# A change to a kernel

A Trainium2 kernel in raw Bass. Each change is traced through the code before it is run; then its result is given, and at the end why.

## The inputs

From the reference program:

~~~python
kernel_name = 'mk_xattn_seq_d2_seqx_r8_7dde93'
~~~

The reference program's inputs, by name, type and shape:

~~~text
x: float32 [32, 64, 256]
ctx_2048: float32 [32, 64, 256]
mask_1x1xSxS2_fc1: float32 [1, 1, 64, 64]
mask_Bx1xSxS2_ff1: float32 [32, 1, 64, 64]
L0_xattn_gamma: float32 [64]
L0_xattn_beta: float32 [64]
L0_xattn_Wq: float32 [512, 64]
L0_xattn_bq: float32 [512]
L0_xattn_Wkv: float32 [1024, 64]
L0_xattn_bkv: float32 [1024]
L0_xattn_Wo: float32 [64, 512]
L0_xattn_bo: float32 [64]
L1_xattn_ln1_s: float32 [256]
L1_xattn_ln1_b: float32 [256]
L1_xattn_w_qkv: float32 [256, 768]
L1_xattn_b_qkv: float32 [768]
L1_xattn_w_ao: float32 [256, 256]
L1_xattn_b_ao: float32 [256]
L1_xattn_ln2_s: float32 [256]
L1_xattn_ln2_b: float32 [256]
L1_xattn_w_q: float32 [256, 256]
L1_xattn_b_q: float32 [256]
L1_xattn_w_kv: float32 [256, 512]
L1_xattn_b_kv: float32 [512]
L1_xattn_w_co: float32 [256, 256]
L1_xattn_b_co: float32 [256]
L1_xattn_ln3_s: float32 [256]
L1_xattn_ln3_b: float32 [256]
L1_xattn_w1: float32 [256, 1024]
L1_xattn_b1: float32 [1024]
L1_xattn_w2: float32 [1024, 256]
L1_xattn_b2: float32 [256]
~~~

## The kernel

This version passes the check below. Parts that the changes do not touch are left out, as marked.

~~~python
from contextlib import ExitStack
import concourse.bass as bass
from concourse import mybir
F32 = mybir.dt.float32
F32R = mybir.dt.float32r
ALU = mybir.AluOpType
ACT = mybir.ActivationFunctionType
AX = mybir.AxisListType
P = 128
B, S, D = 32, 64, 256
NP = B // 2
H0, C0 = 8, 64
QT, KT = D // P, D // P
SCALE0 = float(C0) ** -0.5
# ... lines 15 to 17 left out
        self.idx, self.par, self.before = idx, par, before
# ... lines 19 to 41 left out
def layer0(nc, sb, psum, sem, block, x, ctx, gamma, beta, Wq, bq, Wkv, bkv, Wo, bo, x1, w_att):
    wq2 = sb("wq2", [C0, H0, 2, C0], F32)
    wk2 = sb("wk2", [C0, H0, 2, C0], F32)
    wv2 = sb("wv2", [C0, H0, 2, C0], F32)
    wo_nat = sb("wo_nat", [C0, H0 * C0], F32)
    wo2 = sb("wo2", [C0, H0, 2, C0], F32)
    bq_sb = sb("bq_sb", [C0, H0], F32)
    bv_sb = sb("bv_sb", [C0, H0], F32)
    gamma2 = sb("gamma2", [P, 1], F32)
    beta2 = sb("beta2", [P, 1], F32)
    bo2 = sb("bo2", [P, 1], F32)
    a_st = sb("a_st", [P, H0, P], F32R)
    qbias = sb("qbias", [P, H0], F32)
    wvo_hi = sb("wvo_hi", [P, H0 * C0], F32R)
    wvo_lo = sb("wvo_lo", [P, H0 * C0], F32R)
    obias = sb("obias", [P, 1], F32)
# ... lines 58 to 60 left out
    xd = sb("xd", [P, 2, 2, D], F32)
    cd = sb("cd", [P, 2, 2, D], F32)
    xp = sb("xp", [P, 2, D], F32)
    bnst = sb("bnst", [P, 2, 6], F32)
    mv = sb("mv", [P, 2, 2], F32)
    mvm = sb("mvm", [P, 2, 2], F32)
    dev = sb("dev", [P, 2], F32)
    dev2 = sb("dev2", [P, 2], F32)
    veps = sb("veps", [P, 2], F32)
    rstd = sb("rstd", [P, 2], F32)
    s1 = sb("s1", [P, 2], F32)
    ms1 = sb("ms1", [P, 2], F32)
    s2 = sb("s2", [P, 2], F32)
    xh = sb("xh", [P, 2, 2, D], F32R)
    xn = sb("xn", [P, 2, D], F32)
    xl = sb("xl", [P, 2, 2, D], F32R)
    cs = sb("cs", [P, 2, 2, D], F32R)
    c1 = sb("c1", [P, 2, 2, D], F32R)
    qh = sb("qh", [P, 2, H0, 2, D], F32R)
    ql = sb("ql", [P, 2, 2, H0, D], F32R)
    vw = sb("vw", [P, 2, 2, KT, H0, C0 + 1], F32)
    pt = sb("pt", [P, 2, KT, D], F32)
    nmax = sb("nmax", [P, 2, H0, QT], F32)
    nmaxt = sb("nmaxt", [H0 * QT, 2, P], F32R)
    rden = sb("rden", [P, 2, 2, QT], F32)
    yn = sb("yn", [P, 2, 4, 2, QT, C0], F32)
    ysum = sb("ysum", [P, 2, 4, QT, C0], F32)
    ot = sb("ot", [P, 2, QT, 2, C0], F32)
    T = [psum[:, 0], psum[:, 1]]
    M = [psum[:, 2], psum[:, 3]]
    J = [psum[:, 4], psum[:, 5]]
# ... lines 92 to 98 stand in the diff
    s_c = [sem("ctx_loaded0"), sem("ctx_loaded1")]
    s_xp = [sem("xres_loaded0"), sem("xres_loaded1")]
    s_bn, s_mv, s_st = sem("bn_done"), sem("row_stats"), sem("sample_stats")
    s_dev, s_dev2, s_veps = sem("dev_done"), sem("dev2_done"), sem("var_eps")
    s_aff, s_xh, s_xn, s_xl = sem("affine"), sem("x_high"), sem("x_norm"), sem("x_low")
    s_cs, s_c1, s_csl = sem("ctx_high"), sem("ctx_high_ones"), sem("ctx_low")
    s_q, s_qh, s_ql = sem("q_projected"), sem("q_high"), sem("q_low")
    s_s, s_max = sem("scores_for_max"), sem("max_taken")
    s_mt, s_mtc, s_row = sem("max_transposed"), sem("max_rounded"), [sem("max_row0"), sem("max_row1")]
    s_v, s_vw = sem("v_projected"), sem("v_copied")
    s_t, s_exp, s_pv = sem("scores"), sem("probs"), sem("weighted")
    s_rden, s_yn, s_ysum = sem("denominators"), sem("normalised"), sem("heads_summed")
    s_tick = sem("wait_carrier")
    s_ot, s_x1 = sem("out_transposed"), sem("x1_ready")
# ... lines 113 to 128 stand in the diff
                sp.dma_start(xd[half, p.par], x[bass.ds(p.idx * 2, 2)].rearrange("n c s -> c n s")
                             ).then_inc(s_x[p.par], 16)
            for copy in range(2):
                half = slice(64 * copy, 64 * copy + 64)
                sp.dma_start(cd[half, p.par], ctx[bass.ds(p.idx * 2, 2)].rearrange("n c s -> c n s")
                             ).then_inc(s_c[p.par], 16)
        def max_row(p, n):
            sp.wait_ge(s_mtc, p.idx * 2 + n + 1)
            sp.dma_start(ql[C0:C0 + 1, p.par, n].rearrange("a h (t q) -> a (h t) q", t=QT).bitcast(F32),
                         nmaxt[:, n].bitcast(F32)).then_inc(s_row[n], 16)
        def step(p):
            if exists(p, 0):
                max_row(p, 1)
                wait(sp, s_x1, p.idx - 1)
                sp.dma_start(xp[:, p.par], x[bass.ds(p.idx * 2, 2)].rearrange("n c s -> (n c) s")
                             ).then_inc(s_xp[p.par], 16)
            if exists(p, 3):
                p3 = p.next(3)
                wait(sp, s_xh, 2 * (p3.idx - 1))
                wait(sp, s_xl, p3.idx - 1)
                wait(sp, s_csl, p3.idx - 1)
                wait(sp, s_c1, p3.idx - 1)
                load(p3)
# ... lines 152 to 158 stand in the diff
    @block.gpsimd
    def _(pool):
        nc.gpsimd.memset(ident[:], 0.0).then_inc(s_const, 1)
        nc.gpsimd.memset(mean64[:], 1.0 / C0).then_inc(s_const, 1)
        nc.gpsimd.memset(neghalf[:], -0.5).then_inc(s_const, 1)
        nc.gpsimd.memset(vw[:, :, :, :, :, C0:C0 + 1], 1.0).then_inc(s_const, 1)
# ... lines 165 to 172 stand in the diff
            wait(pool, s_xn, 2 * p.idx)
            wait(pool, s_xl, p.idx)
            nc.gpsimd.tensor_tensor(rstd[:], veps[:], neghalf[:], ALU.pow).then_inc(s_aff, 1)
            pool.wait_ge(s_aff, 4 * p.idx + 1)
            nc.gpsimd.tensor_tensor(s1[:], rstd[:], gamma2[:].broadcast_to([P, 2]), ALU.mult).then_inc(s_aff, 1)
            pool.wait_ge(s_aff, 4 * p.idx + 2)
            nc.gpsimd.tensor_tensor(ms1[:], s1[:], mvm[:, :, 0], ALU.mult).then_inc(s_aff, 1)
            pool.wait_ge(s_aff, 4 * p.idx + 3)
            nc.gpsimd.tensor_tensor(s2[:], beta2[:].broadcast_to([P, 2]), ms1[:], ALU.subtract).then_inc(s_aff, 1)
            pool.wait_ge(s_aff, 4 * p.idx + 4)
            pool.sem_inc(s_tick, 1)
            for n in range(2):
                nc.gpsimd.tensor_scalar(xn[:, n], xd[:, p.par, n], s1[:, n:n + 1], s2[:, n:n + 1],
                                        ALU.mult, ALU.add).then_inc(s_xn, 1)
            pool.wait_ge(s_xn, 2 * p.idx + 2)
            pool.wait_ge(s_xh, 2 * p.idx + 2)
            wait(pool, s_q, H0 * (p.idx - 1))
            nc.gpsimd.tensor_tensor(xl[:, p.par], xn[:], xh[:, p.par].bitcast(F32), ALU.subtract).then_inc(s_xl, 1)
        def prepare_context(p):
            pool.wait_ge(s_xl, p.idx + 1)
            pool.wait_ge(s_cs, p.idx + 1)
            nc.gpsimd.tensor_tensor(cs[C0:P, p.par], cd[C0:P, p.par], cs[C0:P, p.par].bitcast(F32),
                                    ALU.subtract).then_inc(s_csl, 1)
        def sum_heads(p, n):
            pool.wait_ge(s_yn, 8 * p.idx + 4 * n + 4)
            c = 6 * p.idx + 3 * n
            yv = yn[:, n].rearrange("p a b t c -> p (a b) t c")
            a = ysum[:, n]
            wait(pool, s_ysum, c)
            nc.gpsimd.tensor_tensor(a, yv[:, 0:4], yv[:, 4:8], ALU.add).then_inc(s_ysum, 1)
            pool.wait_ge(s_ysum, c + 1)
            nc.gpsimd.tensor_tensor(a[:, 0:2], a[:, 0:2], a[:, 2:4], ALU.add).then_inc(s_ysum, 1)
            pool.wait_ge(s_ysum, c + 2)
            wait(pool, s_ot, p.idx - 1)
            nc.gpsimd.tensor_tensor(ot[:, p.par, :, n], a[:, 0], a[:, 1], ALU.add).then_inc(s_ysum, 1)
        def step(p):
            if exists(p, 1):
                prepare_context(p.next())
                pool.wait_ge(s_csl, p.idx + 2)
            if exists(p, -1):
                sum_heads(p.next(-1), 1)
            if exists(p, 0):
                sum_heads(p, 0)
            if exists(p, 2):
                prepare_x(p.next(2))
        step(Pair(-2, 0, -1))
        step(Pair(-1, 1, -1))
        run_steps(pool, step, 0, NP - 1, 2, NP - 3)
        sum_heads(Pair(NP - 1, (NP - 1) % 2, (NP - 1) // 2), 1)
    @block.scalar
    def _(act):
        act.wait_ge(s_fold, 1)
# ... lines 225 to 231 stand in the diff
            wait(act, s_q, H0 * (p.idx - 1))
            for n in range(2):
                nc.scalar.activation(xh[:, p.par, n], xd[:, p.par, n], ACT.Identity, bias=s2[:, n:n + 1],
                                     scale=s1[:, n:n + 1]).then_inc(s_xh, 1)
        def context_high(p):
            act.wait_ge(s_c[p.par], 32 * (p.before + 1))
            wait(act, s_v, 4 * (p.idx - 1))
            wait(act, s_s, 16 * (p.idx - 1))
            wait(act, s_t, 16 * (p.idx - 1))
            nc.scalar.copy(cs[:, p.par], cd[:, p.par]).then_inc(s_cs, 1)
        def context_ones(p):
            nc.scalar.copy(c1[0:C0, p.par], cd[0:C0, p.par]).then_inc(s_c1, 1)
        def q_high(p, h):
            act.wait_ge(s_q, H0 * p.idx + h + 1)
            if h == 0:
                wait(act, s_s, 16 * (p.idx - 1))
                wait(act, s_t, 16 * (p.idx - 1))
            nc.scalar.activation(qh[:, p.par, h].rearrange("p n s -> p (n s)"), J[h % 2], ACT.Identity,
                                 bias=qbias[:, h:h + 1]).then_inc(s_qh, 1)
        def v_copy(p, n, kt):
            act.wait_ge(s_v, 4 * p.idx + 2 * n + 2 - kt)
            if n == 0 and kt == 1:
                wait(act, s_pv, 16 * (p.idx - 1))
            nc.scalar.copy(vw[:, p.par, n, kt, :, 0:C0], J[kt].rearrange("p (h c) -> p h c", c=C0)
                           ).then_inc(s_vw, 1)
        def exp(p, u):
            act.wait_ge(s_t, 16 * p.idx + u + 1)
            wait(act, s_pv, 16 * p.idx + u - 1)
            nc.scalar.activation(pt[:, u % 2].rearrange("p t q -> p (t q)"), T[u % 2], ACT.Exp
                                 ).then_inc(s_exp, 1)
        def step(p):
            for u in range(16):
                if u < H0 and exists(p, 1):
                    q_high(p.next(), u)
                if exists(p, 0):
                    exp(p, u)
                if u == 0 and exists(p, 1):
                    context_high(p.next())
                if u == 1 and exists(p, 1):
                    context_ones(p.next())
                if u in (11, 12, 13, 14) and exists(p, 1):
                    v_copy(p.next(), (u - 11) // 2, 1 - (u - 11) % 2)
# ... lines 274 to 279 stand in the diff
    def _(dve):
# ... lines 281 to 297 stand in the diff
            for n in range(2):
                nc.vector.bn_stats(bnst[:, n], xd[:, p.par, n]).then_inc(s_bn, 1)
            dve.wait_ge(s_bn, 2 * p.idx + 2)
            wait(dve, s_st, 2 * p.idx)
            wait(dve, s_dev, 2 * p.idx)
            dve.sem_inc(s_tick, 1)
            for n in range(2):
                nc.vector.bn_aggr(mv[:, n], bnst[:, n]).then_inc(s_mv, 1)
        def deviation(p):
            dve.wait_ge(s_st, 2 * p.idx + 1)
            wait(dve, s_aff, 4 * p.idx)
            wait(dve, s_veps, p.idx)
            wait(dve, s_dev2, p.idx)
            nc.vector.tensor_copy(mvm[:], Y[0][:, STATS:STATS + 4].rearrange("p (n k) -> p n k", k=2)).then_inc(s_dev, 1)
            dve.wait_ge(s_dev, 2 * p.idx + 1)
            dve.wait_ge(s_mv, 2 * p.idx + 2)
            nc.vector.tensor_tensor(dev[:], mv[:, :, 0], mvm[:, :, 0], ALU.subtract).then_inc(s_dev, 1)
            dve.wait_ge(s_dev, 2 * p.idx + 2)
            nc.vector.tensor_tensor(dev2[:], dev[:], dev[:], ALU.mult).then_inc(s_dev2, 1)
        def variance(p):
            dve.wait_ge(s_st, 2 * p.idx + 2)
            nc.vector.scalar_tensor_tensor(veps[:], Y[0][:, STATS:STATS + 2], EPS, mvm[:, :, 1], ALU.add, ALU.add
                                           ).then_inc(s_veps, 1)
        def q_low(p, h):
            dve.wait_ge(s_qh, H0 * p.idx + h + 1)
            if h == 0:
                wait(dve, s_t, 16 * (p.idx - 1))
            nc.vector.scalar_tensor_tensor(ql[0:C0, p.par, :, h], J[h % 2][0:C0].rearrange("p (n s) -> p n s", n=2),
                                           qbias[0:C0, h:h + 1], qh[0:C0, p.par, h].bitcast(F32),
                                           ALU.add, ALU.subtract).then_inc(s_ql, 1)
        def maximum(p, k):
# ... lines 329 to 332 left out
            nc.vector.tensor_reduce(out=nmax[:, n, h], in_=M[k % 2].rearrange("p (t k) -> p t k", t=QT),
                                    op=ALU.max, axis=AX.X, negate=True).then_inc(s_max, 1)
        def round_max(p, n):
            dve.wait_ge(s_mt, 2 * p.idx + n + 1)
            wait(dve, s_row[n], 16 * p.idx)
            nc.vector.tensor_copy(nmaxt[:, n], J[0][0:H0 * QT, 0:P]).then_inc(s_mtc, 1)
        def normalise(p, g):
# ... lines 340 to 342 left out
            yb = Y[g % 2][:, 0:2 * QT * (C0 + 1)].rearrange("p (b t c) -> p b t c", t=QT, c=C0 + 1)
            nc.vector.reciprocal(rden[:, g % 2], yb[:, :, :, C0]).then_inc(s_rden, 1)
            dve.wait_ge(s_rden, 8 * p.idx + g + 1)
            if a == 0:
                wait(dve, s_ysum, 6 * (p.idx - 1) + 3 * n + 1)
            nc.vector.tensor_tensor(yn[:, n, a], yb[:, :, :, 0:C0], bc(rden[:, g % 2], 3, C0), ALU.mult
                                    ).then_inc(s_yn, 1)
        def residual(p):
            dve.wait_ge(s_ot, p.idx + 1)
            dve.wait_ge(s_xp[p.par], 16 * (p.before + 1))
            nc.vector.scalar_tensor_tensor(x1[:, p.idx], J[1][:, 0:D], obias[:], xp[:, p.par], ALU.add, ALU.add
                                           ).then_inc(s_x1, 1)
        def step(p):
            for u in range(16):
                if u == 1 and exists(p, 0):
                    round_max(p, 1)
                if u < H0 and exists(p, 1):
                    q_low(p.next(), u)
                if u == 0 and exists(p, -1):
                    normalise(p.next(-1), 7)
                if u == 9 and exists(p, -1):
                    residual(p.next(-1))
                if u == 12 and exists(p, 3):
                    row_stats(p.next(3))
                if u == 3 and exists(p, 2):
                    deviation(p.next(2))
                if u == 7 and exists(p, 2):
                    variance(p.next(2))
                if u % 2 == 1 and u > 1 and exists(p, 0):
                    normalise(p, u // 2 - 1)
                for k in MAX_UNITS[u]:
                    if exists(p, 1):
                        maximum(p.next(), k)
# ... lines 376 to 382 stand in the diff
        residual(Pair(NP - 1, (NP - 1) % 2, (NP - 1) // 2))
# ... lines 384 to 407 stand in the diff
                wait(pe, s_veps, p.idx)
                mm(Y[0][:, STATS:STATS + 4], mean64[:], mv[0:C0].rearrange("p n k -> p (n k)"), start=True, stop=True
                   ).then_inc(s_st, 1)
            else:
                pe.wait_ge(s_dev2, p.idx + 1)
                mm(Y[0][:, STATS:STATS + 2], mean64[:], dev2[0:C0], start=True, stop=True).then_inc(s_st, 1)
        def project_q(p, h):
            if h == 0:
                pe.wait_ge(s_xl, p.idx + 1)
                pe.wait_ge(s_xh, 2 * p.idx + 2)
                wait(pe, s_vw, 4 * p.idx)
            else:
                wait(pe, s_ql, H0 * p.idx + h - 1)
            if h == 2:
                wait(pe, s_mtc, 2 * p.idx)
            mm(J[h % 2], a_st[:, h], xh[:, p.par].rearrange("p n s -> p (n s)"), start=True, stop=False)
            mm(J[h % 2], a_st[:, h], xl[:, p.par].rearrange("p n s -> p (n s)"), start=False, stop=True
               ).then_inc(s_q, 1)
        def scores_for_max(p, k):
            n, h = k // H0, k % H0
            if k == 0:
                pe.wait_ge(s_csl, p.idx + 1)
            if n == 0:
                pe.wait_ge(s_qh, H0 * p.idx + h + 1)
            wait(pe, s_max, 16 * p.idx + k - 1)
            for qt in range(QT):
                last = mm(M[k % 2][:, qt * D:(qt + 1) * D], qh[:, p.par, h, n, qt * P:(qt + 1) * P], cs[:, p.par, n],
                          start=True, stop=True)
            last.then_inc(s_s, 1)
        def transpose_max(p, n):
            pe.wait_ge(s_max, 16 * p.idx + 8 * n + 8)
            nc.tensor.transpose(J[0][0:H0 * QT, 0:P], nmax[:, n].rearrange("p h t -> p (h t)"), ident[:]
                                ).then_inc(s_mt, 1)
        def project_v(p, n, kt):
# ... lines 442 to 448 left out
            keys = slice(kt * P, (kt + 1) * P)
            mm(J[kt], cs[:, p.par, n, keys], wvo_hi[:], start=True, stop=False)
            mm(J[kt], cs[:, p.par, n, keys], wvo_lo[:], start=False, stop=True).then_inc(s_v, 1)
        def scores(p, u):
# ... lines 453 to 459 left out
            for kt in range(KT):
                keys = slice(kt * P, (kt + 1) * P)
                out = T[u % 2][:, kt * D:(kt + 1) * D]
                mm(out, cs[:, p.par, n, keys], qh[:, p.par, h, n], start=True, stop=False)
                last = mm(out, c1[:, p.par, n, keys], ql[:, p.par, n, h], start=False, stop=True)
            last.then_inc(s_t, 1)
        def weigh(p, u):
# ... lines 467 to 473 left out
            for qt in range(QT):
                at = (u % 2 * QT + qt) * (C0 + 1)
                out = Y[u // 2 % 2][:, at:at + C0 + 1]
                for kt in range(KT):
                    last = mm(out, pt[:, u % 2, kt, qt * P:(qt + 1) * P], vw[:, p.par, n, kt, h],
                              start=(kt == 0), stop=(kt == KT - 1))
            last.then_inc(s_pv, 1)
        def transpose_out(p):
            pe.wait_ge(s_ysum, 6 * p.idx + 6)
            for qt in range(QT):
                last = nc.tensor.transpose(J[1][:, qt * P:(qt + 1) * P],
                                           ot[:, p.par, qt].rearrange("q n c -> q (n c)"), ident[:])
            last.then_inc(s_ot, 1)
        def step(p):
            for u in range(16):
                if u < H0 and exists(p, 1):
                    project_q(p.next(), u)
                if u == 0 and exists(p, -1):
                    weigh(p.next(-1), 15)
                if u == 1 and exists(p, 0):
                    if exists(p, 1):
                        pe.wait_ge(s_ql, H0 * (p.idx + 1) + 1)
                    pe.wait_ge(s_vw, 4 * (p.idx + 1))
                    transpose_max(p, 1)
                if u == 2 and exists(p, 2):
                    stats(p.next(2), 0)
                if u == 6 and exists(p, 2):
                    stats(p.next(2), 1)
                if u == 9 and exists(p, -1):
                    pe.wait_ge(s_ql, H0 * (p.idx + 2 if exists(p, 1) else NP))
                    pe.wait_ge(s_vw, 4 * (p.idx + 1))
                    transpose_out(p.next(-1))
                if exists(p, 0):
                    scores(p, u)
                    if u > 0:
                        weigh(p, u - 1)
                for k in MAX_UNITS[u]:
                    if exists(p, 1):
                        scores_for_max(p.next(), k)
                if u == 11 and exists(p, 1):
                    pe.wait_ge(s_ql, H0 * (p.idx + 2))
                    transpose_max(p.next(), 0)
# ... lines 516 to 521 stand in the diff
        pe.wait_ge(s_x1, NP - 1)
        transpose_out(Pair(NP - 1, (NP - 1) % 2, (NP - 1) // 2))
    return s_x1
NH, HD = 16, D // 16
G = D // P
FF = 4 * D
SCALE1 = float(HD) ** -0.5
TOK = 2 * S
class Attention:
    def __init__(self, name, sb, sem, cross):
        cols = 2 * D if cross else D
        self.cross = cross
        self.bnst = sb(name + "_bnst", [P, 6], F32)
        self.mv = sb(name + "_mv", [P, 2], F32)
        self.veps = sb(name + "_veps", [P, 1], F32)
        self.rstd = sb(name + "_rstd", [P, 1], F32)
        self.xc = sb(name + "_xc", [P, D], F32)
        self.hh = sb(name + "_hh", [P, cols], F32R)
        self.hl = sb(name + "_hl", [P, cols], F32R)
        self.qs = sb(name + "_qs", [P, G, TOK], F32)
        self.q8 = sb(name + "_q8", [P, G, 2, 8, S], F32)
        self.kT = sb(name + "_kT", [P, G, TOK], F32)
        self.vz = sb(name + "_vz", [P, 2, 2, D], F32)
        self.t = sb(name + "_t", [P, 2, 8, S], F32)
        self.nmax = sb(name + "_nmax", [P, 2, 8], F32)
        self.den = sb(name + "_den", [P, 2, 8], F32)
        self.rden = sb(name + "_rden", [P, 2, 8], F32)
        self.pT = sb(name + "_pT", [P, 8, P], F32)
        self.yh = sb(name + "_yh", [P, G, TOK], F32R)
        self.yl = sb(name + "_yl", [P, G, TOK], F32R)
        self.xb = sb(name + "_xb", [P, D], F32)
# ... lines 553 to 558 left out
class AttentionWeights:
# ... lines 560 to 581 left out
    def load(self, sp):
        for dst, src in self.loads:
            sp.dma_start(dst, src, allow_slow_non_contiguous=True).then_inc(self.loaded, 16)
class MlpWeights:
# ... lines 586 to 607 left out
    def load(self, sp):
        for dst, src in self.loads:
            sp.dma_start(dst, src, allow_slow_non_contiguous=True).then_inc(self.loaded, 16)
def split_high(nc, raw, hi, scale):
    if scale is None:
        return nc.scalar.copy(hi, raw)
    return nc.scalar.activation(hi, raw, ACT.Copy, scale=scale)
def split_low(nc, raw, hi, lo, scale):
    if scale is None:
        return nc.vector.tensor_tensor(lo, raw, hi.bitcast(F32), ALU.subtract)
    return nc.vector.scalar_tensor_tensor(lo, raw, scale, hi.bitcast(F32), ALU.mult, ALU.subtract)
def layer1_attentions(nc, sb, psum, sem, block, ctx, cross_mask, w, w_mlp, x1):
# ... lines 620 to 640 left out
    QK, V, T = psum[:, 4], psum[:, 5], psum[:, 6]
    YO = psum[:, 7]
    s_const, s_hi, s_lo = sem("const1_set"), sem("w1_high"), sem("w1_low")
# ... lines 644 to 646 left out
    def in_steps(eng, half, after):
        def step(i):
            half(SELF, f2=at(i, 0), b1=at(i, -1), f1=at(i, -2), sm=at(i, -3), b2=at(i, -4))
            half(CROSS, f2=at(i, -2), b1=at(i, -3), f1=at(i, 1), sm=at(i, 0), b2=at(i, -1))
# ... lines 651 to 668 left out
    def _(sp):
        def load(p):
            wait(sp, CROSS.done["transposed"], p)
            sp.dma_start(ctok[:], ctx[bass.ds(p * 2, 2)].rearrange("n t f -> (n t) f")).then_inc(s_ctx, 16)
            wait(sp, CROSS.done["masked"], 2 * p)
            wait(sp, s_ma, p)
            for h2 in range(2):
                sp.dma_start(m_cross[S * h2:S * h2 + S],
                             cross_mask[bass.ds(p * 2, 2), 0].rearrange("n q k -> q n k")).then_inc(s_cm, 16)
        load(0)
        w_mlp.load(sp)
        load(1)
        with sp.Fori(2, NP) as p:
            load(p)
    @block.gpsimd
    def _(pool):
        nc.gpsimd.memset(ident[:], 0.0).then_inc(s_const, 1)
        nc.gpsimd.memset(mask8[:], 1.0).then_inc(s_const, 1)
        nc.gpsimd.memset(neghalf[:], -0.5).then_inc(s_const, 1)
        pool.wait_ge(s_const, 3)
        nc.gpsimd.affine_select(out=ident[:], in_=ident[:], compare_op=ALU.not_equal, fill=1.0, base=0,
                                pattern=[[-1, P]], channel_multiplier=1).then_inc(s_const, 1)
        nc.gpsimd.affine_select(out=mask8[:], in_=mask8[:], compare_op=ALU.is_ge, fill=0.0, base=0,
                                pattern=[[-HD, 8]], channel_multiplier=1).then_inc(s_const, 1)
        pool.wait_ge(s_const, 5)
        nc.gpsimd.affine_select(out=mask8[:], in_=mask8[:], compare_op=ALU.is_ge, fill=0.0, base=HD - 1,
                                pattern=[[HD, 8]], channel_multiplier=-1).then_inc(s_const, 1)
        pool.wait_ge(w.loaded, 16 * len(w.loads))
        nc.gpsimd.tensor_scalar(ma_self[:], m_self[:], 1e4, -1e4, ALU.mult, ALU.add).then_inc(s_const, 1)
        def after(i):
            if i == -1:
                for a in (SELF, CROSS):
                    nc.gpsimd.memset(a.vz[:], 0.0).then_inc(s_vz0, 1)
                pool.wait_ge(s_const, 7)
        def half(a, f2, b1, f1, sm, b2):
            done, o = a.done, other(a)
            if sm is not None:
                for n in range(2):
# ... lines 707 to 710 left out
                    nc.gpsimd.tensor_tensor(o.t[:, n], o.t[:, n], bc(term, 1, 8), ALU.add
# ... lines 712 to 716 left out
            if f2 is not None:
                pool.wait_ge(done["qs"], 2 * f2 + 2)
                wait(pool, done["s"], 2 * f2)
                for n in range(2):
                    q_n = bc(a.qs[:, 1, S * n:S * n + S], 1, 8)
                    nc.gpsimd.tensor_tensor(a.q8[:, 1, n], q_n, bc(mask8[:], 2, S), ALU.mult).then_inc(done["q8_g1"], 1)
                if a.cross:
# ... lines 724 to 726 left out
                    nc.gpsimd.tensor_scalar(ma_cross[:], m_cross[:], 1e4, -1e4, ALU.mult, ALU.add).then_inc(s_ma, 1)
            if b1 is not None:
# ... lines 729 to 731 left out
                nc.gpsimd.tensor_tensor(a.xb[:], x1[:, b1], bias_out[:, 1 if a.cross else 0], ALU.add
                                        ).then_inc(done["xb"], 1)
        in_steps(pool, half, after)
    @block.scalar
    def _(act):
        def split(first, last):
            for raw, hi, _, scale in pieces[first:last]:
                split_high(nc, raw, hi, scale).then_inc(s_hi, 1)
        act.wait_ge(w.loaded, 16 * len(w.loads))
        split(0, 2)
        def after(i):
# ... lines 743 to 750 left out
            if NP <= i < NP + 4:
                raw, hi, _, scale = w_mlp.pieces[i - NP]
                split_high(nc, raw, hi, scale).then_inc(w_mlp.high, 1)
        def half(a, f2, b1, f1, sm, b2):
# ... lines 755 to 769 left out
            if b1 is not None:
                for n in range(2):
# ... lines 772 to 774 left out
                    nc.scalar.copy(a.pT[:, 4 * n:4 * n + 4].rearrange("p a q -> p (a q)"), PB[:, n]).then_inc(done["pT"], 1)
# ... lines 776 to 782 left out
            if f1 is not None:
                act.wait_ge(o.done["transposed"], f1 + 1)
                wait(act, o.done["v"], f1)
                nc.scalar.copy(o.hh[:], T[:, 0:o.hh.shape[1]]).then_inc(o.done["hh"], 1)
# ... lines 787 to 793 left out
            if f2 is not None:
                act.wait_ge(done["v"], f2 + 1)
                wait(act, done["y"], f2)
                for n in range(2):
                    for hp2 in range(2):
                        src = V[S * n:S * n + S, 0:D].rearrange("k (gj a h d) -> k gj a h d", a=2, h=2, d=HD)[:, :, hp2]
                        dst = a.vz[S * hp2:S * hp2 + S, n].rearrange("k h (gj a c d) -> k gj a c h d", a=2, c=2, d=HD)
                        for h2 in range(2):
                            nc.scalar.copy(dst[:, :, hp2, h2, h2], src[:, :, h2]).then_inc(done["vz"], 1)
        in_steps(act, half, after)
    @block.vector
    def _(dve):
        def split(first, last):
            for n in range(first, last):
                raw, hi, lo, scale = pieces[n]
                dve.wait_ge(s_hi, n + 1)
                split_low(nc, raw, hi, lo, scale).then_inc(s_lo, 1)
        dve.wait_ge(w.loaded, 16 * len(w.loads))
        dve.wait_ge(s_const, 7)
        def after(i):
            if i == -1:
                split(0, 3)
                dve.wait_ge(s_b, 1)
                nc.vector.tensor_tensor(bias1[:], V[:, 0:3 * G], bias1[:], ALU.add).then_inc(s_bf, 1)
                nc.vector.tensor_tensor(bias2[:, 0:G], V[:, 16:16 + G], bias2[:, 0:G], ALU.add).then_inc(s_bf, 1)
                dve.wait_ge(s_bf, 2)
                nc.vector.tensor_scalar(bias1[:, 0:G], bias1[:, 0:G], SCALE1, None, ALU.mult).then_inc(s_bf, 1)
                nc.vector.tensor_scalar(bias2[:, 0:G], bias2[:, 0:G], SCALE1, None, ALU.mult).then_inc(s_bf, 1)
# ... lines 822 to 824 left out
            if NP <= i < NP + 4:
                raw, hi, lo, scale = w_mlp.pieces[i - NP]
                dve.wait_ge(w_mlp.high, i - NP + 1)
                split_low(nc, raw, hi, lo, scale).then_inc(w_mlp.low, 1)
        def half(a, f2, b1, f1, sm, b2):
            done, o, bias = a.done, other(a), (bias2 if a.cross else bias1)
            odone = o.done
            if f1 is not None:
# ... lines 833 to 843 left out
                nc.vector.tensor_scalar(o.veps[:], o.mv[:, 1:2], EPS, None, ALU.add).then_inc(odone["veps"], 1)
            if sm is not None:
                for n in range(2):
# ... lines 847 to 852 left out
                    if n == 0:
                        dve.wait_ge(odone["nmax"], 2 * sm + 1)
                        nc.vector.tensor_tensor(o.t[:, 0], o.t[:, 0], bc(o.nmax[:, 0], 2, S), ALU.add
                                                ).then_inc(odone["shifted"], 1)
            if f1 is not None:
                dve.wait_ge(odone["rstd"], f1 + 1)
                wait(dve, odone["transposed"], f1)
                nc.vector.tensor_scalar(o.xc[:], x1[:, f1], o.mv[:, 0:1], o.rstd[:], ALU.subtract, ALU.mult
                                        ).then_inc(odone["xc"], 1)
            if f2 is not None:
                dve.wait_ge(done["qs"], 2 * f2 + 1)
                wait(dve, done["s"], 2 * f2)
                for n in range(2):
                    q_n = bc(a.qs[:, 0, S * n:S * n + S], 1, 8)
                    nc.vector.tensor_tensor(a.q8[:, 0, n], q_n, bc(mask8[:], 2, S), ALU.mult).then_inc(done["q8_g0"], 1)
            if b2 is not None:
                dve.wait_ge(odone["o"], b2 + 1)
                dve.wait_ge(odone["xb"], b2 + 1)
                nc.vector.tensor_tensor(x1[:, b2], YO[:, D:2 * D], o.xb[:], ALU.add).then_inc(odone["x"], 1)
            if sm is not None:
                dve.wait_ge(odone["exp"], 2 * sm + 1)
                wait(dve, odone["rden"], 2 * sm)
                nc.vector.tensor_reduce(out=o.den[:, 0], in_=o.t[:, 0], op=ALU.add, axis=AX.X).then_inc(odone["den"], 1)
                dve.wait_ge(odone["den"], sm + 1)
                for n in range(2):
# ... lines 878 to 881 left out
                    nc.vector.tensor_tensor(o.t[:, n], o.t[:, n], bc(o.rden[:, n], 2, S), ALU.mult
                                            ).then_inc(odone["probs"], 1)
            if f1 is not None:
                dve.wait_ge(odone["hh"], f1 + 1)
                wait(dve, odone["v"], f1)
                nc.vector.tensor_tensor(o.hl[:], T[:, 0:o.hl.shape[1]], o.hh[:].bitcast(F32), ALU.subtract
                                        ).then_inc(odone["hl"], 1)
            if b1 is not None:
                for g in range(G):
                    dve.wait_ge(done["yh"], 2 * b1 + 2)
                    wait(dve, done["o"], b1)
                    nc.vector.scalar_tensor_tensor(a.yl[:, g], YO[:, g * TOK:(g + 1) * TOK],
                                                   bias[:, 2 * G + g:2 * G + g + 1], a.yh[:, g].bitcast(F32),
                                                   ALU.add, ALU.subtract).then_inc(done["yl"], 1)
            if f2 is not None:
                wait(dve, done["p_transposed"], 2 * f2)
                for n in range(2):
# ... lines 899 to 902 left out
                    nc.vector.tensor_tensor(a.t[:, n], SB[:, n].rearrange("p (h k) -> p h k", k=S), bc(mask, 1, 8),
                                            ALU.mult).then_inc(done["masked"], 1)
        in_steps(dve, half, after)
    @block.tensor
    def _(pe):
        mm = nc.tensor.matmul
        pe.wait_ge(w.loaded, 16 * len(w.loads))
        pe.wait_ge(s_const, 7)
        def after(i):
            if i == -1:
                for at_col, raw, n, blocks in ((0, w.qkv, 0, 3 * G), (16, w.cq, 1, G)):
                    for m in range(blocks):
                        for kt in range(G):
                            last = mm(V[:, at_col + m:at_col + m + 1], raw[:, kt, m * P:(m + 1) * P],
# ... lines 917 to 922 left out
            if i == NP + 1:
                pe.wait_ge(w_mlp.loaded, 16 * len(w_mlp.loads))
                pe.wait_ge(CROSS.done["hl"], NP)
                for m in range(FF // P):
                    for kt in range(G):
                        last = mm(w_mlp.product[:, m:m + 1], w_mlp.w1_raw[:, kt, m * P:(m + 1) * P],
                                  w_mlp.lnb[:, kt:kt + 1], start=(kt == 0), stop=(kt == G - 1))
                last.then_inc(w_mlp.multiplied, 1)
        def three(out, pairs):
            n = len(pairs)
            for k, ((lh, ll), (rh, rl)) in enumerate(pairs):
                mm(out, lh, rh, start=(k == 0), stop=False)
                mm(out, ll, rh, start=False, stop=False)
                last = mm(out, lh, rl, start=False, stop=(k == n - 1))
            return last
        def half(a, f2, b1, f1, sm, b2):
            done, o = a.done, other(a)
            if f2 is not None:
# ... lines 941 to 943 left out
                for m in range(2 * G):
                    pairs = []
                    for kt in range(G):
                        src = D if a.cross and m >= G else 0
                        cols = slice(src + kt * TOK, src + (kt + 1) * TOK)
# ... lines 949 to 957 left out
            if b2 is not None:
                pe.wait_ge(o.done["yl"], 2 * b2 + 2)
                hi, lo = (wco_hi, wco_lo) if o.cross else (wao_hi, wao_lo)
                pairs = [((o.yh[:, g], o.yl[:, g]), (hi[:, g], lo[:, g])) for g in range(G)]
# ... lines 962 to 971 left out
            if f2 is not None:
# ... lines 973 to 975 left out
                for kt in range(G):
                    src = D if a.cross else 0
                    cols = slice(src + kt * TOK, src + (kt + 1) * TOK)
# ... lines 979 to 982 left out
            if f1 is not None:
                wait(pe, done["hl"], before(o, f1))
                wait(pe, o.done["hl"], f1)
                if o.cross:
                    pe.wait_ge(s_ctx, 16 * (f1 + 1))
                    for kt in range(G):
                        nc.tensor.transpose(T[:, D + kt * TOK:D + (kt + 1) * TOK], ctok[:, kt * P:(kt + 1) * P], ident[:])
                pe.wait_ge(o.done["xc"], f1 + 1)
                for kt in range(G):
                    last = nc.tensor.transpose(T[:, kt * TOK:(kt + 1) * TOK], o.xc[:, kt * P:(kt + 1) * P], ident[:])
                last.then_inc(o.done["transposed"], 1)
            if b1 is not None:
# ... lines 995 to 998 left out
                for n in range(2):
                    for g in range(G):
                        for jj in range(2):
                            for h2 in range(2):
                                at_f = g * P + jj * S
                                last = mm(YO[S * jj:S * jj + S, g * TOK + n * S:g * TOK + (n + 1) * S],
# ... lines 1005 to 1007 left out
            if f2 is not None:
# ... lines 1009 to 1011 left out
                for g in range(G):
                    for n in range(2):
                        pe.wait_ge(done["q8_g1" if g else "q8_g0"], 2 * f2 + n + 1)
                        for r in range(4):
                            hp = 4 * g + r
                            last = mm(SB[:, n, hp * S:(hp + 1) * S],
# ... lines 1018 to 1021 left out
        in_steps(pe, half, after)
def layer1_mlp(nc, sb, psum, sem, block, w, x1, out):
    NG, GT = NP // 2, 2 * TOK
    M = FF // P
# ... lines 1026 to 1036 left out
    gf = sb("mlp_gelu", [P, M, GT], F32)
    gh = sb("mlp_gelu_high", [P, 2, M, GT], F32R)
    gl = sb("mlp_gelu_low", [P, 2, M, GT], F32R)
    res = sb("mlp_result", [P, 2, 2, D], F32)
    H = psum[:, 0:4]
    T, O = psum[:, 4], psum[:, 5]
    s_const, s_bf = sem("const2_set"), sem("bias1_folded")
# ... lines 1044 to 1051 left out
    def _(sp):
        def step(q):
            if exists(q, 0, NG):
                sp.wait_ge(s_res, q.idx + 1)
                sp.dma_start(out[bass.ds(q.idx * 4, 4)].rearrange("(i n) c s -> (n c) i s", n=2), res[:, q.par]
                             ).then_inc(s_out[q.par], 16)
        run_steps(sp, step, 0, NG - 1, 2, 5)
        for par in range(2):
            sp.wait_ge(s_out[par], 16 * NG // 2)
    @block.gpsimd
    def _(pool):
        nc.gpsimd.memset(ident[:], 0.0).then_inc(s_const, 1)
        nc.gpsimd.memset(neghalf[:], -0.5).then_inc(s_const, 1)
        pool.wait_ge(s_const, 2)
        nc.gpsimd.affine_select(out=ident[:], in_=ident[:], compare_op=ALU.not_equal, fill=1.0, base=0,
                                pattern=[[-1, P]], channel_multiplier=1).then_inc(s_const, 1)
        pool.wait_ge(s_const, 3)
        pool.wait_ge(w.loaded, 16 * len(w.loads))
        def step(q):
# ... lines 1071 to 1075 left out
            if exists(q, 0, NG):
                wait(pool, s_res, q.idx)
                nc.gpsimd.tensor_tensor(xb[:], x1[:, bass.ds(q.idx * 2, 2)], bc(bias2[:], 1, 2), ALU.add).then_inc(s_xb, 1)
# ... lines 1079 to 1082 left out
    def _(act):
        act.wait_ge(s_bf, 1)
        def step(q):
            if exists(q, 1, NG):
                n = q.next()
                for m in range(M):
# ... lines 1089 to 1094 left out
                    if m % 2 == 1:
                        act.wait_ge(s_g, 8 * n.idx + m + 1)
                        wait(act, s_o, 2 * (n.idx - 1))
                        nc.scalar.copy(gh[:, n.par, m - 1:m + 1], gf[:, m - 1:m + 1]).then_inc(s_gh, 1)
            if exists(q, 2, NG):
# ... lines 1100 to 1102 left out
                nc.scalar.copy(hh[:].rearrange("p k t -> p (k t)"), T).then_inc(s_hh, 1)
# ... lines 1104 to 1107 left out
    def _(dve):
        dve.wait_ge(w.multiplied, 1)
        nc.vector.tensor_tensor(bias1[:], w.product, bias1[:], ALU.add).then_inc(s_bf, 1)
        def norm(n):
# ... lines 1112 to 1122 left out
            nc.vector.tensor_scalar(veps[:], mv[:, :, 1], EPS, None, ALU.add).then_inc(s_veps, 1)
        def step(q):
            if exists(q, 2, NG):
                norm(q.next(2))
            if exists(q, 1, NG):
                n = q.next()
                for k in range(4):
                    dve.wait_ge(s_gh, 4 * n.idx + k + 1)
                    wait(dve, s_o, 2 * (n.idx - 1))
                    nc.vector.tensor_tensor(gl[:, n.par, 2 * k:2 * k + 2], gf[:, 2 * k:2 * k + 2],
                                            gh[:, n.par, 2 * k:2 * k + 2].bitcast(F32), ALU.subtract).then_inc(s_gl, 1)
# ... lines 1134 to 1137 left out
            if exists(q, 2, NG):
# ... lines 1139 to 1141 left out
                nc.vector.tensor_tensor(hl[:].rearrange("p k t -> p (k t)"), T,
                                        hh[:].rearrange("p k t -> p (k t)").bitcast(F32), ALU.subtract).then_inc(s_hl, 1)
            if exists(q, 0, NG):
# ... lines 1145 to 1147 left out
                nc.vector.tensor_tensor(res[:, q.par].rearrange("p i s -> p (i s)"), O,
                                        xb[:].rearrange("p i s -> p (i s)"), ALU.add).then_inc(s_res, 1)
        def centre(n):
            dve.wait_ge(s_rstd, n.idx + 1)
            wait(dve, s_t, n.idx)
            for k in range(2):
                nc.vector.tensor_scalar(xc[:, k], x1[:, n.idx * 2 + k], mv[:, k, 0:1], rstd[:, k:k + 1], ALU.subtract,
                                        ALU.mult).then_inc(s_xc, 1)
# ... lines 1156 to 1159 left out
    def _(pe):
        mm = nc.tensor.matmul
        pe.wait_ge(s_const, 3)
        pe.wait_ge(w.low, len(w.pieces))
        def step(q):
            if exists(q, 1, NG):
                n = q.next()
                pe.wait_ge(s_hl, n.idx + 1)
                for m in range(M):
# ... lines 1169 to 1171 left out
                    for kt in range(G):
                        hi, lo = w1_hi[:, kt, m * P:(m + 1) * P], w1_lo[:, kt, m * P:(m + 1) * P]
                        mm(o, hi, hh[:, kt], start=(kt == 0), stop=False)
                        mm(o, lo, hh[:, kt], start=False, stop=False)
                        last = mm(o, hi, hl[:, kt], start=False, stop=(kt == G - 1))
                    if m % 2 == 1:
                        last.then_inc(s_h, 1)
            if exists(q, 2, NG):
# ... lines 1180 to 1182 left out
                for k in range(2):
                    for kt in range(G):
                        last = nc.tensor.transpose(T[:, kt * GT + k * TOK:kt * GT + (k + 1) * TOK],
                                                   xc[:, k, kt * P:(kt + 1) * P], ident[:])
                last.then_inc(s_t, 1)
            if exists(q, 0, NG):
                pe.wait_ge(s_gl, 4 * q.idx + 4)
                wait(pe, s_res, q.idx)
                for k in range(2):
                    o = O[:, k * D:(k + 1) * D]
                    tok = slice(k * TOK, (k + 1) * TOK)
                    for m in range(M):
                        mm(o, gh[:, q.par, m, tok], w2_hi[:, m], start=(m == 0), stop=False)
                        mm(o, gh[:, q.par, m, tok], w2_lo[:, m], start=False, stop=False)
                        last = mm(o, gl[:, q.par, m, tok], w2_hi[:, m], start=False, stop=(m == M - 1))
# ... lines 1198 to 1213 left out
                def sem(name):
                    return enter(stack, nc.semaphore, name)
# ... lines 1216 to 1247 left out
~~~

## The check

Each version is built for the chip and then run in the instruction-level simulator with its race detector on. The run must end, and the outputs must be finite and agree with the reference within bounds. A version can fail by a data race, a semaphore race, a deadlock, NaN or inf, wrong values, a read of memory that it has not written, or a refusal by the build. The simulator fills memory that was never written with NaN and refuses most reads of bytes that still belong to an earlier tile. The race detector takes semaphore waits and drains, with what follows from them, as order. Queue order serves between TensorE's matmuls and transposes, except in the row-tile case below; on another engine it does not order a compute instruction's write after an earlier compute instruction's read, whatever the distance. It also counts as data races, when nothing orders them, two engines on one PSUM bank and 32-partition quadrant, reads included; two matmuls from different row tiles of one tiling mode into one bank and quadrant; and two Pool instructions in which different Q7 cores both read or both write the same 16 partitions, the cores being counted from each operand's start partition. A wait on an engine's compute instruction covers its earlier compute instructions. Most reads of SBUF or PSUM bytes last written under another tensor's name are refused, padding included.

## Change 1, to the kernel above

~~~diff
--- before.py
+++ after.py
@@ -92,7 +92,8 @@
     Y = [psum[:, 6], psum[:, 7]]
     STATS = 2 * QT * (C0 + 1)
     MAX_UNITS = [[], [], [0], [1], [2], [3], [4], [5], [6], [7, 8], [9], [10], [11], [12], [13], [14, 15]]
-    s_w, s_const, s_ones = sem("w_loaded"), sem("const_set"), sem("ones_set")
+    s_zeros = sem("zeros_set")
+    s_wqk, s_w, s_const, s_ones = sem("wq_wk_loaded"), sem("w_loaded"), sem("const_set"), sem("ones_set")
     s_wot, s_wot_ev = sem("wo_transposed"), sem("wo_copied")
     s_fold, s_fold_ev, s_fold_lo = sem("folded"), sem("fold_high"), sem("fold_low")
     s_x = [sem("x_loaded0"), sem("x_loaded1")]
@@ -113,16 +114,9 @@
     @block.sync
     def _(sp):
         for copy in range(2):
-            sp.dma_start(wq2[:, :, copy], Wq.rearrange("(h o) c -> o h c", o=C0)).then_inc(s_w, 16)
-            sp.dma_start(wk2[:, :, copy], Wkv[0:H0 * C0].rearrange("(h o) c -> o h c", o=C0)).then_inc(s_w, 16)
-            sp.dma_start(wv2[:, :, copy], Wkv[H0 * C0:].rearrange("(h o) c -> o h c", o=C0)).then_inc(s_w, 16)
-            half = slice(64 * copy, 64 * copy + 64)
-            sp.dma_start(gamma2[half], gamma.rearrange("(c a) -> c a", a=1)).then_inc(s_w, 16)
-            sp.dma_start(beta2[half], beta.rearrange("(c a) -> c a", a=1)).then_inc(s_w, 16)
-            sp.dma_start(bo2[half], bo.rearrange("(c a) -> c a", a=1)).then_inc(s_w, 16)
-        sp.dma_start(wo_nat[:], Wo).then_inc(s_w, 16)
-        sp.dma_start(bq_sb[:], bq.rearrange("(h o) -> o h", o=C0), allow_slow_non_contiguous=True).then_inc(s_w, 16)
-        sp.dma_start(bv_sb[:], bkv[H0 * C0:].rearrange("(h o) -> o h", o=C0), allow_slow_non_contiguous=True).then_inc(s_w, 16)
+            sp.dma_start(wq2[:, :, copy], Wq.rearrange("(h o) c -> o h c", o=C0)).then_inc(s_wqk, 16)
+            sp.dma_start(wk2[:, :, copy], Wkv[0:H0 * C0].rearrange("(h o) c -> o h c", o=C0)).then_inc(s_wqk, 16)
+        sp.dma_start(bq_sb[:], bq.rearrange("(h o) -> o h", o=C0), allow_slow_non_contiguous=True).then_inc(s_wqk, 16)
         def load(p):
             for copy in range(2):
                 half = slice(64 * copy, 64 * copy + 64)
@@ -152,7 +146,17 @@
             if exists(p, 1):
                 max_row(p.next(), 0)
         load(Pair(0, 0, 0))
+        sp.dma_start(wo_nat[:], Wo).then_inc(s_w, 16)
+        for copy in range(2):
+            sp.dma_start(wv2[:, :, copy], Wkv[H0 * C0:].rearrange("(h o) c -> o h c", o=C0)).then_inc(s_w, 16)
+            half = slice(64 * copy, 64 * copy + 64)
+            sp.dma_start(gamma2[half], gamma.rearrange("(c a) -> c a", a=1)).then_inc(s_w, 16)
+            sp.dma_start(beta2[half], beta.rearrange("(c a) -> c a", a=1)).then_inc(s_w, 16)
+            sp.dma_start(bo2[half], bo.rearrange("(c a) -> c a", a=1)).then_inc(s_w, 16)
+        sp.dma_start(bv_sb[:], bkv[H0 * C0:].rearrange("(h o) -> o h", o=C0), allow_slow_non_contiguous=True).then_inc(s_w, 16)
         load(Pair(1, 1, 0))
+        sp.wait_ge(s_zeros, 1)
+        sp.wait_ge(s_ones, 3)
         w_att.load(sp)
         step(Pair(-1, 1, -1))
         run_steps(sp, step, 0, NP - 1, 2, NP - 5)
@@ -165,8 +169,10 @@
         pool.wait_ge(s_const, 1)
         nc.gpsimd.affine_select(out=ident[:], in_=ident[:], compare_op=ALU.not_equal, fill=1.0, base=0,
                                 pattern=[[-1, P]], channel_multiplier=1).then_inc(s_const, 1)
-        pool.wait_ge(s_w, 16 * 15)
         pool.wait_ge(s_const, 5)
+        nc.gpsimd.memset(ql[C0:P, 0].bitcast(F32), 0.0).then_inc(s_zeros, 1)
+        pool.wait_ge(s_zeros, 1)
+        pool.wait_ge(s_w, 16 * 10)
         def prepare_x(p):
             pool.wait_ge(s_veps, p.idx + 1)
             wait(pool, s_xh, 2 * p.idx)
@@ -225,7 +231,6 @@
         for b in range(2):
             nc.scalar.activation(a_st[:, 4 * b:4 * b + 4], T[b].rearrange("p (h c) -> p h c", c=P), ACT.Copy,
                                  scale=SCALE0).then_inc(s_fold_ev, 1)
-        nc.scalar.copy(wvo_hi[:], M[0]).then_inc(s_fold_ev, 1)
         nc.scalar.activation(qbias[:], M[1][:, 0:H0], ACT.Copy, scale=SCALE0).then_inc(s_fold_ev, 1)
         def prepare_x(p):
             act.wait_ge(s_aff, 4 * p.idx + 4)
@@ -274,6 +279,8 @@
                 if u == 11 and exists(p, 2):
                     prepare_x(p.next(2))
         step(Pair(-2, 0, -1))
+        act.wait_ge(s_fold, 2)
+        nc.scalar.copy(wvo_hi[:], M[0]).then_inc(s_fold_ev, 1)
         step(Pair(-1, 1, -1))
         run_steps(act, step, 0, NP - 1, 2, NP - 3)
     @block.vector
@@ -281,17 +288,7 @@
         nc.vector.memset(c1[C0:P].bitcast(F32), 0.0).then_inc(s_ones, 1)
         dve.wait_ge(s_ones, 1)
         nc.vector.memset(c1[C0:C0 + 1].bitcast(F32), 1.0).then_inc(s_ones, 1)
-        nc.vector.memset(ql[C0:P].bitcast(F32), 0.0).then_inc(s_ones, 1)
-        dve.wait_ge(s_wot, 1)
-        for copy in range(2):
-            nc.vector.tensor_copy(wo2[:, :, copy], J[0][0:C0].rearrange("o (h c) -> o h c", c=C0)).then_inc(s_wot_ev, 1)
-        dve.wait_ge(s_fold_ev, 4)
-        for b in range(2):
-            hi = a_st[C0:P, 4 * b:4 * b + 4]
-            nc.vector.scalar_tensor_tensor(hi, T[b][C0:P].rearrange("p (h c) -> p h c", c=P), SCALE0,
-                                           hi.bitcast(F32), ALU.mult, ALU.subtract).then_inc(s_fold_lo, 1)
-        nc.vector.tensor_tensor(wvo_lo[:], M[0], wvo_hi[:].bitcast(F32), ALU.subtract).then_inc(s_fold_lo, 1)
-        nc.vector.tensor_tensor(obias[:], M[1][:, 32:33], bo2[:], ALU.add).then_inc(s_fold_lo, 1)
+        nc.vector.memset(ql[C0:P, 1].bitcast(F32), 0.0).then_inc(s_ones, 1)
         def row_stats(p):
             dve.wait_ge(s_x[p.par], 32 * (p.before + 1))
             wait(dve, s_mv, 2 * p.idx)
@@ -376,7 +373,18 @@
                 if u == 11 and exists(p, 1):
                     round_max(p.next(), 0)
         row_stats(Pair(0, 0, 0))
+        dve.wait_ge(s_fold_ev, 3)
+        for b in range(2):
+            hi = a_st[C0:P, 4 * b:4 * b + 4]
+            nc.vector.scalar_tensor_tensor(hi, T[b][C0:P].rearrange("p (h c) -> p h c", c=P), SCALE0,
+                                           hi.bitcast(F32), ALU.mult, ALU.subtract).then_inc(s_fold_lo, 1)
+        dve.wait_ge(s_wot, 1)
+        for copy in range(2):
+            nc.vector.tensor_copy(wo2[:, :, copy], J[0][0:C0].rearrange("o (h c) -> o h c", c=C0)).then_inc(s_wot_ev, 1)
         step(Pair(-2, 0, -1))
+        dve.wait_ge(s_fold_ev, 4)
+        nc.vector.tensor_tensor(wvo_lo[:], M[0], wvo_hi[:].bitcast(F32), ALU.subtract).then_inc(s_fold_lo, 1)
+        nc.vector.tensor_tensor(obias[:], Y[1][:, 0:1], bo2[:], ALU.add).then_inc(s_fold_lo, 1)
         step(Pair(-1, 1, -1))
         run_steps(dve, step, 0, NP - 1, 2, NP - 5)
         normalise(Pair(NP - 1, (NP - 1) % 2, (NP - 1) // 2), 7)
@@ -384,24 +392,17 @@
     @block.tensor
     def _(pe):
         mm = nc.tensor.matmul
-        pe.wait_ge(s_w, 16 * 15)
+        pe.wait_ge(s_wqk, 16 * 5)
+        for h in range(H0):
+            mm(T[h // 4][:, h % 4 * P:(h % 4 + 1) * P], wq2[:, h].rearrange("o a c -> o (a c)"),
+               wk2[:, h].rearrange("o a c -> o (a c)"), start=True, stop=True)
+            last = mm(M[1][:, h:h + 1], wk2[:, h].rearrange("o a c -> o (a c)"), bq_sb[:, h:h + 1], start=True, stop=True)
+        last.then_inc(s_fold, 1)
+        pe.wait_ge(s_w, 16 * 10)
         pe.wait_ge(s_const, 5)
         for h in range(H0):
             last = nc.tensor.transpose(J[0][0:C0, h * C0:(h + 1) * C0], wo_nat[:, h * C0:(h + 1) * C0], ident[0:C0, 0:C0])
         last.then_inc(s_wot, 1)
-        for h in range(H0):
-            mm(T[h // 4][:, h % 4 * P:(h % 4 + 1) * P], wq2[:, h].rearrange("o a c -> o (a c)"),
-               wk2[:, h].rearrange("o a c -> o (a c)"), start=True, stop=True)
-            mm(M[1][:, h:h + 1], wk2[:, h].rearrange("o a c -> o (a c)"), bq_sb[:, h:h + 1], start=True, stop=True)
-        pe.wait_ge(s_wot_ev, 2)
-        for h in range(H0):
-            mm(M[0][:, h * C0:(h + 1) * C0], wv2[:, h].rearrange("o a c -> o (a c)"), wo2[:, h, 0], start=True, stop=True)
-        for h in range(H0):
-            last = mm(M[1][:, 32:33], wo2[:, h].rearrange("o a c -> o (a c)"), bv_sb[:, h:h + 1],
-                      start=(h == 0), stop=(h == H0 - 1))
-        last.then_inc(s_fold, 1)
-        pe.wait_ge(s_fold_lo, 4)
-        pe.wait_ge(s_ones, 3)
         def stats(p, k):
             if k == 0:
                 pe.wait_ge(s_mv, 2 * p.idx + 2)
@@ -516,6 +517,16 @@
                 if u in (11, 12, 13, 14) and exists(p, 1):
                     project_v(p.next(), (u - 11) // 2, 1 - (u - 11) % 2)
         step(Pair(-2, 0, -1))
+        pe.wait_ge(s_wot_ev, 2)
+        for h in range(H0):
+            mm(M[0][:, h * C0:(h + 1) * C0], wv2[:, h].rearrange("o a c -> o (a c)"), wo2[:, h, 0], start=True, stop=True)
+        for h in range(H0):
+            last = mm(Y[1][:, 0:1], wo2[:, h].rearrange("o a c -> o (a c)"), bv_sb[:, h:h + 1],
+                      start=(h == 0), stop=(h == H0 - 1))
+        last.then_inc(s_fold, 1)
+        pe.wait_ge(s_fold_lo, 4)
+        pe.wait_ge(s_ones, 3)
+        pe.wait_ge(s_zeros, 1)
         step(Pair(-1, 1, -1))
         run_steps(pe, step, 0, NP - 1, 2, NP - 3)
         weigh(Pair(NP - 1, (NP - 1) % 2, (NP - 1) // 2), 15)
~~~

### Trace

1. Hunks in order.
 - Semaphores: adds `s_zeros` and `s_wqk`.
 - SP head: only `wq2`, `wk2` (two copies) and `bq_sb` remain first, now on `s_wqk`.
 - SP middle: after `load(Pair(0, 0, 0))` come `wo_nat`, `wv2`, `gamma2`, `beta2`, `bo2`, `bv_sb` on `s_w`; after `load(Pair(1, 1, 0))`, waits on `s_zeros` 1 and `s_ones` 3.
 - Pool: memset of `ql[C0:P, 0]`, a self-wait, and `s_w` at 16*10.
 - ACT: the `wvo_hi` copy moves from the prologue to after `step(Pair(-2, 0, -1))`, behind `s_fold` 2.
 - DVE: memset of `ql` shrinks to parity 1; the fold work moves behind `row_stats(Pair(0, 0, 0))`, split by `step(Pair(-2, 0, -1))`; `obias` now reads `Y[1][:, 0:1]`.
 - PE: fold of `T[0]`, `T[1]`, `M[1]` goes first, then the `wo` transposes into `J[0]`; the `M[0]` and `Y[1]` products and the waits on `s_fold_lo`, `s_ones`, `s_zeros` follow `step(Pair(-2, 0, -1))`.

2. DMA counts. `s_wqk`: two copies of two loads plus `bq_sb`, 5 DMAs, 80; PE waits `16 * 5`. `s_w`: `wo_nat` 1, two copies of four loads 8, `bv_sb` 1, total 10, 160; PE and Pool wait `16 * 10`. The Trainium skill (DMA page) warns that partial counts on a shared semaphore say nothing about which bytes landed; both waits are for the full total, so every one of the loads has landed. Closed.

3. Who reads each weight, and behind which wait? `wq2`, `wk2`, `bq_sb`: PE, after `pe.wait_ge(s_wqk, 16 * 5)`. `wo_nat`, `wv2`, `bv_sb`: PE, after `pe.wait_ge(s_w, 16 * 10)`. `gamma2`, `beta2`: Pool, after its own `s_w` wait. `bo2`: DVE, which has no `s_w` wait; it has `dve.wait_ge(s_wot, 1)` earlier, and that increment sits on a PE transpose behind PE's `s_w` wait. `ident` and `mean64`: PE waits `s_const` 5 ahead of the transposes, hence ahead of the now earlier `stats`. All closed.

4. Pool memset `ql[C0:P, 0]`. The operand starts at partition 64, so its Q7 cores differ from those of start-0 instructions on the same partitions. Is it unordered with a neighbour? Before it stands `pool.wait_ge(s_const, 5)`: four memsets plus one `affine_select` make 5, so all earlier Pool work is complete. After it stands `pool.wait_ge(s_zeros, 1)`. Both sides are fenced. It writes SBUF through an F32 view of an F32R buffer, as the DVE memset does for parity 1, and touches no PSUM.

5. Other accesses of `ql`. DVE `q_low` writes partitions 0 to 63, disjoint. The SP `max_row` DMA writes row 64 of either parity. Could it precede a memset? The first `max_row` is in `step(Pair(-1, 1, -1))`, after `sp.wait_ge(s_zeros, 1)` and `sp.wait_ge(s_ones, 3)`. PE reads `ql` in `scores`, after its own `s_ones` 3 and `s_zeros` 1. `s_ones` is reached by three DVE memsets, the third being `ql[C0:P, 1]`; together with the Pool memset of `ql[C0:P, 0]` they cover rows 64 to 127 of both parities, and of `c1` as well. No NaN padding remains.

6. PE prologue banks. First the h loop writes `T[0]`, `T[1]` (banks 0, 1) and `M[1]` columns 0 to 7 (bank 3); the last matmul increments `s_fold` to 1. PE matmuls complete in program order per the skill's TensorE page, so this covers the `T` products. ACT waits `s_fold` 1 and reads `T[0]`, `T[1]`, `M[1]`, giving `s_fold_ev` 1, 2, 3. DVE waits 3 before reading `T[b][C0:P]`, so ACT has left those banks. The `qbias` increment being third rather than fourth is matched by this new constant. `a_st[C0:P]` was written by ACT and is rewritten by DVE after that same wait.

7. `J[0]` (bank 4). Transposes give `s_wot` 1; DVE copies to `wo2`, giving `s_wot_ev` 1 and 2; PE waits 2 before the `M[0]` products. `J[0]` is next written by `project_q` of pair 0 in `step(Pair(-1, 1, -1))`, behind `s_fold_lo` 4. Ordered.

8. PE `step(Pair(-2, 0, -1))`: index -2, so only offsets 2 and up exist; the action is `stats` of pair 0 at u 2 and 6, writing `Y[0]` (bank 6). While it runs DVE may read `T` or `J[0]`, and ACT `T` or `M[1]`; no shared bank. DVE `deviation` and `variance` read `Y[0]` behind `s_st` 1 and 2, and the second `stats` waits `s_dev2` 1, after the read of the first. No collision.

9. The second fold. PE writes `M[0]` (bank 2) and `Y[1]` column 0 (bank 7), `s_fold` becomes 2. ACT waits `s_fold` 2, copies `M[0]` to `wvo_hi`, `s_fold_ev` becomes 4. DVE waits 4, then reads `M[0]` and `Y[1]`; the latter's write is ordered through ACT's wait. `s_fold_lo` gets 1, 2 from `a_st` and 3, 4 from `wvo_lo` and `obias`; PE waits 4. Could the earlier value of M[0] be needed in step -2? No reader or writer of `M[0]` exists there. The accumulation into `Y[1]` starts with `start=(h == 0)` and no other group uses that bank until `weigh`, later than `s_fold_lo` 4. That wait also separates the K=64 row tile from the K=128 matmuls into banks 0 to 4 and 7.

10. Deadlock? Chain for the prologue: DVE `row_stats(0)` needs `s_x[0]` 32 only. DVE then needs `s_fold_ev` 3, needing `s_fold` 1, needing `s_wqk`. `s_wot` needs `s_w` and `s_const`. PE `stats(0, 0)` needs `s_mv` 2, already issued by DVE. `stats(0, 1)` needs `s_dev2` 1, from DVE's `step(Pair(-2, 0, -1))` at u 3, which waits `s_st` 1. `variance` at u 7 gives `s_veps` 1. Pool `prepare_x(0)` then gives `s_aff` 4; ACT's `prepare_x(0)` in step -2 gives `s_xh` 2; ACT reaches `s_fold` 2, which needs PE past both `stats` and `s_wot_ev` 2, both issued by DVE before or within step -2. DVE at u 12 runs `row_stats(1)`, needing `s_x[1]` 32 from SP's `load(Pair(1, 1, 0))`, which precedes the new SP waits. DVE then waits `s_fold_ev` 4. No cycle.

11. SP's new waits depend on the Pool memset, which stands before Pool's `s_w` wait, and on the DVE memsets at its head. SP has already issued all `s_w` loads. No block.

12. Later reads of moved results. `qbias` (ACT write) is read by ACT `q_high` after `s_q`, whose matmul followed `s_fold_lo` 4, itself after `s_fold_ev` 3. `a_st`, `wvo_hi`, `wvo_lo` are read by PE behind `s_fold_lo` 4. `obias` is read by DVE in `residual` behind `s_ot`, whose chain runs through PE after `s_fold_lo` 4. `T` and `M` are next written by PE after that wait as well. Values are algebraically the same; the `obias` column merely moves.

13. Lines holding `exists`, `wait` and `run_steps` are left out; their unchanged use gives no new demand. Semaphore use grows by two; no total can be formed, and SBUF does not grow.

14. Weighing: the riskiest new accesses are the Pool memset at start partition 64, closed by `pool.wait_ge(s_zeros, 1)` and SP's matching wait, and the `Y[1]` read, closed by `dve.wait_ge(s_fold_ev, 4)`. No fault was met; the forecast is that the version passes.

Verdict before the run: it passes the check (chance of passing: 88 in 100).

### Result

The version passed the check.

## Why change 1 passed

A near version failed with a semaphore race:

~~~text
SemaphoreRace: DVE (I-1236) waits for semaphore $104 ones_set >= 1, which can be met by DVE (I-1234) (incremented it to 1) and also by Pool (I-252) (incremented it to 2): on hardware the wait may pass after either.
~~~

From that version to this one:

~~~diff
--- before.py
+++ after.py
@@ -93,4 +93,5 @@
     STATS = 2 * QT * (C0 + 1)
     MAX_UNITS = [[], [], [0], [1], [2], [3], [4], [5], [6], [7, 8], [9], [10], [11], [12], [13], [14, 15]]
+    s_zeros = sem("zeros_set")
     s_wqk, s_w, s_const, s_ones = sem("wq_wk_loaded"), sem("w_loaded"), sem("const_set"), sem("ones_set")
     s_wot, s_wot_ev = sem("wo_transposed"), sem("wo_copied")
@@ -155,5 +156,6 @@
         sp.dma_start(bv_sb[:], bkv[H0 * C0:].rearrange("(h o) -> o h", o=C0), allow_slow_non_contiguous=True).then_inc(s_w, 16)
         load(Pair(1, 1, 0))
-        sp.wait_ge(s_ones, 4)
+        sp.wait_ge(s_zeros, 1)
+        sp.wait_ge(s_ones, 3)
         w_att.load(sp)
         step(Pair(-1, 1, -1))
@@ -169,6 +171,6 @@
                                 pattern=[[-1, P]], channel_multiplier=1).then_inc(s_const, 1)
         pool.wait_ge(s_const, 5)
-        nc.gpsimd.memset(ql[C0:P, 0].bitcast(F32), 0.0).then_inc(s_ones, 1)
-        pool.wait_ge(s_ones, 4)
+        nc.gpsimd.memset(ql[C0:P, 0].bitcast(F32), 0.0).then_inc(s_zeros, 1)
+        pool.wait_ge(s_zeros, 1)
         pool.wait_ge(s_w, 16 * 10)
         def prepare_x(p):
@@ -524,5 +526,6 @@
         last.then_inc(s_fold, 1)
         pe.wait_ge(s_fold_lo, 4)
-        pe.wait_ge(s_ones, 4)
+        pe.wait_ge(s_ones, 3)
+        pe.wait_ge(s_zeros, 1)
         step(Pair(-1, 1, -1))
         run_steps(pe, step, 0, NP - 1, 2, NP - 3)
~~~

The weakest place is the `ql` memset that moves from DVE to Pool: a second engine now takes part in setting up padding that DVE used to do alone. DVE's next instruction after its first `c1` memset sits behind `dve.wait_ge(s_ones, 1)`. That wait must mean the zeros of `c1[C0:P]` are down before row `C0` is set to 1.0.

In this version `s_ones` is raised only by three DVE memsets, and the Pool memset raises `s_zeros`. Value 1 therefore has one possible source. SP and PE wait for `s_ones` 3 and `s_zeros` 1 before they touch the padding rows of `ql`.

The near version put `.then_inc(s_ones, 1)` on the Pool memset and waited for 4. Its message says the DVE wait for `ones_set >= 1` "can be met by DVE (I-1234)" and "also by Pool (I-252)". I-1234 is likely the memset of `c1[C0:P]`, and I-252 likely that of `ql[C0:P, 0]`. The total of 4 was right; the early wait at 1 was ambiguous. If the Pool increment met it, the wait would say nothing about the first `c1` memset, whose rows include the row that the next one writes.

The deciding rule comes from the message: a wait must not be one that an increment it does not count can meet, unless that increment is ordered after the wait or after the increments that the wait counts. A chip result is not run.

The trace in hindsight. The forecast was right. Step 5 decided it by counting `s_ones` to 3 from three DVE memsets and pairing it with `s_zeros` 1; step 4 fenced the Pool memset. The recount agrees: 5 DMAs and 80 on `s_wqk`, 10 and 160 on `s_w`, 5 on `s_const`, 4 each on `s_fold_ev` and `s_fold_lo`. The trace never asked whether DVE's early wait for 1 could be met by another engine, which is the risk the near version shows; step 5 gives the facts only. Steps 8 and 10 rest on `exists` and `wait`, left out, as step 13 says; the pass settles those doubts for the simulator.

To carry over. When a memset moves to another engine, check every wait on the semaphore it raises, low-valued ones included: if another engine's increment, ordered neither after such a wait nor after the increments that the wait counts, can meet it, the total being right does not help.
